# A change to a kernel

A Trainium2 kernel in raw Bass for eight cores. Each change is traced through the code before it is run; then its result is given, and at the end why.

## The inputs

From the reference program:

~~~python
kernel_name = 'mk_seq_preln_d1_jaxref_1024_5c959d'
def setup_inputs(seed: int = 0):
    np.random.seed(seed)
    _w = jnp.asarray
    def _L0_attn_setup():
        import jax, jax.numpy as jnp
        import numpy as np
        B, S, D = (4, 2048, 1024)
        key = jax.random.key(seed)
        k1, k2, k3, k4 = jax.random.split(key, 4)
        scale = 1.0 / np.sqrt(D)
        x = jax.random.normal(k1, (B, S, D), dtype=jnp.float32)
        Wq = jax.random.normal(k2, (D, D), dtype=jnp.float32) * scale
        Wk = jax.random.normal(k3, (D, D), dtype=jnp.float32) * scale
        Wv = jax.random.normal(k4, (D, D), dtype=jnp.float32) * scale
        return {'x': x, 'Wq': Wq, 'Wk': Wk, 'Wv': Wv}
    _L0_attn_in = _L0_attn_setup()
    def _L0_ffn_setup():
        import jax, jax.numpy as jnp
        import numpy as np
        E = 8
        K = 2
        D = 1024
        F = 1024
        B, S = (2, 2048)
        key = jax.random.key(seed)
        ks = jax.random.split(key, 8)
        sc = 1.0 / np.sqrt(D)
        scf = 1.0 / np.sqrt(F)
        return {'x': jax.random.normal(ks[0], (B, S, D), dtype=jnp.float32), 'gate_w': jax.random.normal(ks[1], (D, E), dtype=jnp.float32) * sc, 'sw_gate': jax.random.normal(ks[2], (D, F), dtype=jnp.float32) * sc, 'sw_up': jax.random.normal(ks[3], (D, F), dtype=jnp.float32) * sc, 'sw_down': jax.random.normal(ks[4], (F, D), dtype=jnp.float32) * scf, 'ew_gate': jax.random.normal(ks[5], (E, D, F), dtype=jnp.float32) * sc, 'ew_up': jax.random.normal(ks[6], (E, D, F), dtype=jnp.float32) * sc, 'ew_down': jax.random.normal(ks[7], (E, F, D), dtype=jnp.float32) * scf}
    _L0_ffn_in = _L0_ffn_setup()
    _d = {
        "L0_attn_x": _L0_attn_in["x"],
        "L0_attn_Wq": _L0_attn_in["Wq"],
        "L0_attn_Wk": _L0_attn_in["Wk"],
        "L0_attn_Wv": _L0_attn_in["Wv"],
        "L0_ffn_gate_w": _L0_ffn_in["gate_w"],
        "L0_ffn_sw_gate": _L0_ffn_in["sw_gate"],
        "L0_ffn_sw_up": _L0_ffn_in["sw_up"],
        "L0_ffn_sw_down": _L0_ffn_in["sw_down"],
        "L0_ffn_ew_gate": _L0_ffn_in["ew_gate"],
        "L0_ffn_ew_up": _L0_ffn_in["ew_up"],
        "L0_ffn_ew_down": _L0_ffn_in["ew_down"],
    }
    _x0 = _d["L0_attn_x"]
    _d["L0_attn_x"] = jax.random.normal(jax.random.fold_in(jax.random.key(seed), 1), (8, 4096, 1024), dtype=_x0.dtype)
    del _x0
    return _d
~~~

## The kernel

This version passes the check below. Parts that the changes do not touch are left out, as marked.

~~~python
import contextlib
import numpy as np
import ml_dtypes
import concourse.bass as bass
import concourse.mybir as mybir
from concourse.bass_utils import run_bass_kernel_spmd
F32 = mybir.dt.float32
BF16 = mybir.dt.bfloat16
I32 = mybir.dt.int32
AF = mybir.ActivationFunctionType
OP = mybir.AluOpType
AX = mybir.AxisListType
D = 1024
S = 4096
NBIN = 512
TC = 512
NCH = S // TC
NTT = TC // 128
NE = 8
NXR = 12
BATCHES = ((0, 1, 2, 3), (4, 5, 6), (7,))
NBT = 4 * NTT
NYR = 6
EPS = 1e-5
GR = 256
NGRAN = 2 * S // GR + NE - 1
NPAIR = 15
NSHORT = NGRAN - 2 * NPAIR
PAD = 512
PLACES = []
for _i in range(NPAIR):
    PLACES.append((2 * _i, 4))
    if _i in (1, 3, 4, 6, 8, 9, 11, 13, 14):
        PLACES.append((2 * NPAIR + sum(1 for _p in PLACES if _p[1] == 2), 2))
NPL = len(PLACES)
TILE0 = [sum(_p[1] for _p in PLACES[:_s]) for _s in range(NPL + 1)]
assert 2 * TC * BATCHES[-1][0] > NE * (2 * GR - 1)
MC_K512, MC_EOFF, MC_REV, MC_E8, MC_GI = 0, 8, 16, 24, 32
MC_GH, MC_GL, MC_P, MC_NH = MC_GI + NGRAN, MC_GI + 2 * NGRAN, MC_GI + 3 * NGRAN, MC_GI + 3 * NGRAN + 1
MC_ALL = MC_NH + 1
def _host_consts():
# ... lines 42 to 46 left out
    h = NBIN // 2
    ceven = np.concatenate([Cre[:, :h], Cim[:, :h]], axis=1)
    codd = np.concatenate([Cre[:, h:], Cim[:, h:]], axis=1)
    n = np.arange(D // 2)
    A = (2.0 / D) * np.cos(2 * np.pi * np.outer(perm, n) / D)
    A[0, :] = 1.0 / D
    B = -(2.0 / D) * np.sin(2 * np.pi * np.outer(perm, n) / D)
    B[0, :] = (1.0 / D) * np.cos(np.pi * n)
    def pack(arr, kt):
        f = arr.shape[1]
        return np.ascontiguousarray(
            arr.reshape(kt, 128, f).transpose(1, 0, 2).reshape(128, kt * f))
# ... lines 59 to 84 left out
        "pay0": pay.reshape(128, -1),
        "t1init": t1,
        "zrows": bfa(np.zeros((PAD, D))),
    }
def _events():
    ev = []
    for c in range(NCH):
        s, n = c - 1, c + 1
        a = lambda *pieces: ev.extend((k, c, i) for k, i in pieces)
        b = (lambda *pieces: ev.extend((k, n, i) for k, i in pieces)) if n < NCH else (lambda *pieces: None)
        f = (lambda *pieces: ev.extend((k, s, i) for k, i in pieces)) if c else (lambda *pieces: None)
        r = f if any(s == g[-1] for g in BATCHES) else (lambda *pieces: None)
        ev.append(("begin", c, 0))
        a(("specA", 0))
        f(("inv", 0), ("inv", 1))
        a(("specB", 0))
        f(("nm2", 0), ("inv", 2))
        a(("prod", 0), ("scan", 0), ("g", 0))
        f(("nm2", 1), ("inv", 3))
        a(("specA", 1))
        f(("nm2", 2))
        a(("specB", 1), ("prod", 1), ("specA", 2), ("scan", 1), ("g", 1), ("specB", 2))
        f(("nm2", 3), ("tp2", 0), ("tp2", 1))
        a(("prod", 2), ("specA", 3))
        f(("tp2", 2), ("tp2", 3))
        a(("scan", 2), ("g", 2), ("specB", 3))
        f(("gate", 0))
        a(("prod", 3))
        f(("hid", 0))
        r(("soft", 0))
        a(("scan", 3))
        f(("hid", 1))
        a(("g", 3))
        f(("hid", 2))
        r(("top2", 0))
        if n < NCH:
            b(("st1", 0))
            f(("hid", 3))
            r(("prefix", 0))
            b(("st1", 1), ("nm1", 0))
            f(("hid", 4))
            b(("st1", 2), ("nm1", 1))
            f(("hid", 5))
            r(("place", 0))
            b(("st1", 3), ("nm1", 2))
            f(("hid", 6), ("hid", 7))
            b(("nm1", 3))
            f(("down", 0))
            b(("tp1", 0))
            f(("down", 1))
            b(("tp1", 1))
            f(("down", 2))
            b(("tp1", 2))
            f(("down", 3))
            b(("tp1", 3))
            ev.extend(("scat", i, 0) for i in {4: (0,), 5: (1, 2), 6: (3,)}.get(c, ()))
        else:
            f(("hid", 3))
            a(("inv", 0), ("inv", 1))
            f(("hid", 4), ("prefix", 0))
            a(("nm2", 0))
            f(("hid", 5))
            a(("inv", 2))
            f(("place", 0), ("first", 0))
            a(("nm2", 1), ("inv", 3))
            f(("hid", 6))
            a(("nm2", 2))
            f(("hid", 7))
            a(("nm2", 3))
            f(("down", 0))
            a(("tp2", 0))
            f(("down", 1))
            a(("tp2", 1))
            f(("down", 2))
            a(("tp2", 2))
            f(("down", 3))
            a(("tp2", 3), ("gate", 0))
            ev.extend(("scat", i, 0) for i in (4, 5, 6))
            ev.append(("early", c, 0))
            a(("soft", 0), ("top2", 0), ("hid", 0), ("hid", 1), ("prefix", 0), ("hid", 2), ("place", 0),
              ("scat", 0), ("meta", 0), ("hid", 3), ("meta", 1), ("hid", 4), ("meta", 2), ("hid", 5),
              ("meta", 3), ("hid", 6), ("hid", 7), ("down", 0), ("down", 1), ("down", 2), ("down", 3))
    return ev
EVENTS = _events()
class Tick:
    def __init__(self, sem):
        self.sem = sem
        self.n = 0
    def up(self, instr):
        self.n += 1
        instr.then_inc(self.sem, 1)
        return self.n
def _build():
    nc = bass.Bass("TRN2", target_bir_lowering=False, dynamic_dma_scratch_size=8192)
    x_d = nc.dram_tensor("x", [S, D], F32, kind="ExternalInput")
    y_d = nc.dram_tensor("y", [S + PAD, D], F32, kind="ExternalOutput")
    w_dr = [nc.dram_tensor(nm, [128, 8 * D], F32, kind="ExternalInput")
            for nm in ("wq", "wk", "wv")]
    gw_d = nc.dram_tensor("gw", [D, 8], F32, kind="ExternalInput")
    sw_dr = [nc.dram_tensor(nm, [128, 8 * D], F32, kind="ExternalInput")
             for nm in ("swg", "swu", "swd")]
    ew_dr = [nc.dram_tensor(nm, [NE * 128, 8 * D], F32, kind="ExternalInput")
             for nm in ("ewg", "ewu", "ewd")]
    cst_d = {nm: nc.dram_tensor(nm, list(sh), dt, kind="ExternalInput")
# ... lines 189 to 194 left out
    eb_d = [nc.dram_tensor(nm, [NE * 128, 8 * D], BF16, kind="Internal")
            for nm in ("ebg", "ebu", "ebd")]
    xl_d = nc.dram_tensor("xl", [S + PAD, D], BF16, kind="Internal")
    t1_d = nc.dram_tensor("t1", [NE * S + PAD, 2], I32, kind="Internal")
    stack = contextlib.ExitStack()
    first = contextlib.ExitStack()
    second = contextlib.ExitStack()
    def sbuf(name, cols, dt=BF16, of=stack):
        return of.enter_context(nc.sbuf_tensor(name, [128, cols], dt))
    psum = lambda name, cols: stack.enter_context(nc.psum_tensor(name, [128, cols], F32))
    sem = lambda name: stack.enter_context(nc.semaphore(name))
    IDENT = sbuf("IDENT", 128)
    TRI = sbuf("TRI", 128)
    ONES = sbuf("ONES", 128)
    GW = sbuf("GW", 64)
    METAC = sbuf("METAC", MC_ALL, F32)
    ZERO = sbuf("ZERO", 8, F32)
    PAY = sbuf("PAY", 4 * S // 128, I32)
    IDX = sbuf("IDX", 2 * S // 128, I32)
    TAB0 = sbuf("TAB0", 2 * TILE0[1], I32)
    XLNTB = sbuf("XLNTB", 8 * TC)
    XLN = sbuf("XLN", NTT * D)
    HU = sbuf("HU", 8 * TC)
    SSB = sbuf("SSB", TC)
    STATS = sbuf("STATS", 2 * 12, F32)
    AGGR = sbuf("AGGR", 16, F32)
    VE = sbuf("VE", 8, F32)
    RSTD = sbuf("RSTD", 8, F32)
    SHIFT = sbuf("SHIFT", 8, F32)
    CARRY = sbuf("CARRY", 8, F32)
    RT = [sbuf(f"RT{i}", NBT, F32) for i in range(5)]
    LOG, SECOND, HOT1, HOT2, RANK = (sbuf(nm, NBT * 8, F32) for nm in ("LOG", "SECOND", "HOT1", "HOT2", "RANK"))
    MASK = sbuf("MASK", NBT * 8)
    BASE = sbuf("BASE", NBT * 8 + 8, F32)
    TAKEN = sbuf("TAKEN", 9, F32)
    F8 = sbuf("F8", 8, F32)
    F1 = sbuf("F1", 1, F32)
    FIDX = sbuf("FIDX", 2, I32)
    M_sb = [sbuf(f"M{i}", 8 * D, of=first) for i in range(3)]
    AINV = sbuf("AINV", 4 * NBIN, of=first)
    BINV = sbuf("BINV", 4 * NBIN, of=first)
    XLNTA = sbuf("XLNTA", 8 * TC, of=first)
    KRE = sbuf("KRE", 2 * TC, of=first)
    KIM = sbuf("KIM", 2 * TC, of=first)
    VRE = sbuf("VRE", TC, of=first)
    VIM = sbuf("VIM", TC, of=first)
    QRE = sbuf("QRE", 2 * TC, of=first)
    QIM = sbuf("QIM", 2 * TC, of=first)
    PROD = sbuf("PROD", 8 * TC, of=first)
    MEM = sbuf("MEM", 2 * TC, F32, of=first)
    TMPV = sbuf("TMPV", TC, of=first)
    TMPP = sbuf("TMPP", TC, of=first)
    SH = sbuf("SH", 3 * 8 * D, of=first)
    X = sbuf("X", NXR * D, F32, of=first)
    first.close()
    RING = [sbuf(f"RING{i}", 8 * D, of=second) for i in range(5)]
    MB = [sbuf(f"MB{i}", NGRAN * 8, F32, of=second) for i in range(2)]
    ML = [sbuf(f"ML{i}", NGRAN, F32, of=second) for i in range(8)]
    M8 = [sbuf(f"M8_{i}", 8, F32, of=second) for i in range(6)]
    M1 = [sbuf(f"M1_{i}", 1, F32, of=second) for i in range(2)]
    WIDX = sbuf("WIDX", NGRAN, I32, of=second)
    TI4 = sbuf("TI4", NGRAN, I32, of=second)
    TI2 = sbuf("TI2", NGRAN, I32, of=second)
    TAB = sbuf("TAB", 2 * TILE0[-1], I32, of=second)
    RING.append(sbuf("RING5", 8 * D, of=second))
    XT1 = sbuf("XT1", 8 * TC, of=second)
    YR = [sbuf(f"YR{i}", D, F32, of=second) for i in range(NYR)]
    second.close()
    XT = (XLNTB, XT1)
    PA = psum("PA", 1024)
    PB = psum("PB", 1024)
    PCD = psum("PCD", 1024)
    PE2 = psum("PE2", 512)
    PTR = psum("PTR", 512)
    CH = (PCD[:, 0:512], PCD[:, 512:1024], PE2[:, :])
    PAIR = (PA, PB)
    TP2 = (PA[:, 0:512], PA[:, 512:1024], PB[:, 0:512], PB[:, 512:1024])
    TPX = (PTR[:, :], PE2[:, :])
# ... lines 273 to 280 left out
    t1_out = sem("t1_out")
# ... lines 282 to 288 left out
    pe_tp1 = sem("pe_tp1")
# ... lines 290 to 297 left out
    act_spec = sem("act_spec")
    act_xt1 = sem("act_xt1")
# ... lines 300 to 302 left out
    act_xln1 = sem("act_xln1")
# ... lines 304 to 321 left out
    dve_step = sem("dve_step")
    pool_rs1 = sem("pool_rs1")
    pool_rs2 = sem("pool_rs2")
    pool_g = sem("pool_g")
    pool_step = sem("pool_step")
    def xt(c, tl):
        s = (4 * c + tl) % NXR
        return X[:, s * D:(s + 1) * D]
    def xslot(tt):
        return XLN[:, tt * D:(tt + 1) * D]
    STAGE = ([X[:, (4 + k) * D:(5 + k) * D] for k in range(8)],
             [SH[:, 2 * k * D:2 * (k + 1) * D].bitcast(F32) for k in range(8)],
             [M_sb[2][:, 2 * k * D:2 * (k + 1) * D].bitcast(F32) for k in range(4)]
             + [AINV[:, :].bitcast(F32), BINV[:, :].bitcast(F32)]
             + [XLNTA[:, 2 * k * D:2 * (k + 1) * D].bitcast(F32) for k in range(2)])
    PROJ_PARTS = ((2, 2), (2, 2), (3, 2))
    WPM = ((XLNTB[:, :], HU[:, :]), (SH[:, 16 * D:20 * D], SH[:, 20 * D:24 * D]),
           (X[:, 8 * D:10 * D].bitcast(BF16), X[:, 10 * D:12 * D].bitcast(BF16)))
    TP2L = (PCD[:, 0:512], PCD[:, 512:1024], PE2[:, :], PCD[:, 0:512])
    def batch_of(c):
        i = next(i for i, g in enumerate(BATCHES) if c in g)
        return i, NTT * len(BATCHES[i]), BATCHES[i][0]
    def g_sem(gm):
        cn, m = gm // 4, gm % 4
        return (dve_g3, cn + 1) if m == 3 else (pool_g, cn * 3 + m + 1)
    def n_of(s):
        return PLACES[s][1] * 128
    def tab(s):
        return TAB0[:, :] if s == 0 else TAB[:, 2 * TILE0[s]:2 * TILE0[s + 1]]
    def tensor_prog(pe):
        def chain(out, parts, signal=None, last_needs=None):
            for k, (l, r) in enumerate(parts):
                if last_needs is not None and k == len(parts) - 1:
                    pe.wait_ge(*last_needs)
                i = pe.matmul(out, l, r, start=(k == 0), stop=(k == len(parts) - 1))
            if signal is not None:
                i.then_inc(signal, 1)
        def transposes(bank, tile, signal):
            to = bank.bitcast(BF16)
            for k in range(8):
                i = pe.transpose(to[:, k * 128:(k + 1) * 128],
                                 xslot(tile)[:, k * 128:(k + 1) * 128], IDENT[:, :])
            i.then_inc(signal, 1)
        def spec(cn, m, j):
            q = m * 6 + j
            if q >= 3 or cn:
                pe.wait_ge(act_spec, cn * 24 + q - 2)
            if q == 0:
                pe.wait_ge(act_xt1, cn * 4 + 4)
            w, part = ((1, 0), (1, 1), (0, 0), (2, 0), (2, 1), (0, 1))[j]
            col = (m // 2) * 512 + part * 256 + (m % 2) * 128
            chain(CH[j % 3],
                  [(M_sb[w][:, k * D + col:k * D + col + 128], XLNTA[:, k * TC:(k + 1) * TC])
                   for k in range(8)], pe_spec)
        def inverse(cn, tt):
            if tt == 0 and cn == 0:
                pe.wait_ge(cst_in["a_inv"], 16)
                pe.wait_ge(cst_in["b_inv"], 16)
            if tt == 0:
                pe.wait_ge(act_spec, cn * 24 + 24)
                pe.wait_ge(pool_g, cn * 3 + 3)
                pe.wait_ge(dve_g3, cn + 1)
# ... lines 384 to 390 left out
            for par in range(2):
                chain(pair[:, par * 512:(par + 1) * 512],
# ... lines 393 to 395 left out
                      pe_inv if par else None)
        def hidden(n, fm, wg, wu, src, cols):
            pair = PAIR[fm % 2]
            if fm >= 2:
                pe.wait_ge(act_silu, n - 1)
            chain(pair[:, 0:cols],
                  [(wg[:, k * D + fm * 128:k * D + (fm + 1) * 128], src[:, k * TC:k * TC + cols])
                   for k in range(8)], pe_h)
            if fm >= 2:
                pe.wait_ge(dve_hu, n - 1)
            chain(pair[:, 512:512 + cols],
                  [(wu[:, k * D + fm * 128:k * D + (fm + 1) * 128], src[:, k * TC:k * TC + cols])
                   for k in range(8)], pe_u)
        def down(acc, wd, tl, hu_all):
            for dh in range(2):
                chain(acc[:, dh * 512:(dh + 1) * 512],
                      [(HU[:, k * TC + tl * 128:k * TC + (tl + 1) * 128],
                        wd[:, k * D + dh * 512:k * D + (dh + 1) * 512]) for k in range(8)],
                      pe_down if dh else None, hu_all if dh == 0 else None)
        def tp1(cn, t):
            if not cn and not t:
                pe.wait_ge(cst_in["ident"], 16)
            pe.wait_ge(act_xln1, cn * 4 + t + 1)
            if cn or t:
                pe.wait_ge(act_xt1, cn * 4 + t)
            if t == 0 and cn >= 2:
                pe.wait_ge(dve_logit, cn - 1)
                if cn - 2 == BATCHES[batch_of(cn - 2)[0]][-1]:
                    pe.wait_ge(dve_pos, batch_of(cn - 2)[0] + 1)
            transposes(PTR[:, :], t, pe_tp1)
        for w in range(3):
            for par in range(2):
                if w == 0:
                    pe.wait_ge(cst_in["codd" if par else "ceven"], 16)
                pe.wait_ge(dve_wsum, 8 * w + 4 * (par + 1))
                for dm in range(8):
# ... lines 432 to 434 left out
                    chain(CH[i % 3],
                          [(WPM[w][par][:, k * D + dm * 128:k * D + (dm + 1) * 128],
                            PROD[:, par * 4 * NBIN + k * NBIN:par * 4 * NBIN + (k + 1) * NBIN])
                           for k in range(4)], pe_m)
        for t in range(NTT):
            tp1(0, t)
        pe.wait_ge(cst_in["tri"], 16)
        pe.wait_ge(cst_in["ones"], 16)
        pe.wait_ge(gw_in, 16)
        pe.wait_ge(act_m, 48)
        for kind, c, a in EVENTS:
            if kind == "specA":
                for j in range(3):
                    spec(c, a, j)
            elif kind == "specB":
                for j in range(3, 6):
                    spec(c, a, j)
            elif kind == "inv":
                inverse(c, a)
            elif kind == "tp1":
                tp1(c, a)
            elif kind == "tp2":
                pe.wait_ge(act_xln2, c * 4 + a + 1)
# ... lines 458 to 486 left out
            elif kind == "down":
# ... lines 488 to 491 left out
                else:
                    pe.wait_ge(dve_hu, c * 8 + 7 + a)
                down(PAIR[a % 2], SH[:, 16 * D:24 * D], a, (dve_hu, c * 8 + 8) if a == 0 else None)
        def tpx(s, t):
            i = TILE0[s] + t
            pe.wait_ge(row_in[t], 16 * (sum(1 for p in PLACES[:s] if p[1] > t) + 1))
            if i >= 2:
                pe.wait_ge(act_xtx, i - 1)
            else:
                pe.wait_ge(dve_pos, len(BATCHES))
            transposes(TPX[i % 2], t, pe_tpx)
        for t in range(PLACES[0][1]):
            tpx(0, t)
        for s in range(NPL):
            nt = PLACES[s][1]
            cols = n_of(s)
            for fm in range(8):
                n = NCH * 8 + s * 8 + fm
                if fm < 2:
                    if s == 0:
                        pe.wait_ge(dve_add, NCH * 4 - 1 + fm)
                    elif fm == 1 or PLACES[s - 1][1] == 4:
                        pe.wait_ge(dve_y, TILE0[s - 1] + 2 if fm == 0 else TILE0[s])
                if fm == 0:
                    pe.wait_ge(act_xtx, TILE0[s + 1])
                    pe.wait_ge(ring_in[3 * s % 6], 16 * (s // 2 + 1))
                    pe.wait_ge(ring_in[(3 * s + 1) % 6], 16 * (s // 2 + 1))
                hidden(n, fm, RING[3 * s % 6], RING[(3 * s + 1) % 6], XT[s % 2], cols)
                if s + 1 < NPL and fm >= 8 - PLACES[s + 1][1]:
                    tpx(s + 1, fm - 8 + PLACES[s + 1][1])
            pe.wait_ge(ring_in[(3 * s + 2) % 6], 16 * (s // 2 + 1))
            hu = NCH * 8 + s * 8
            for tl in range(nt):
                last = tl == nt - 1
                acc = PB if last else (PA if tl == 1 else PCD)
                if tl == 0 and s:
                    pe.wait_ge(dve_y, TILE0[s] - 1)
                elif tl == 2:
                    pe.wait_ge(dve_y, TILE0[s] + 1)
                if tl == 0:
                    pe.wait_ge(dve_hu, hu + 7)
                down(acc, RING[(3 * s + 2) % 6], tl, (dve_hu, hu + 8) if tl == 0 else None)
    def scalar_prog(act):
        def xt_copy(dest, bank, t, signal):
            act.copy(out=dest[:, :].rearrange("p (k n) -> p k n", n=TC)[:, :, t * 128:(t + 1) * 128],
                     in_=bank.bitcast(BF16).rearrange("p (k n) -> p k n", n=128)).then_inc(signal, 1)
        def tp1(cn, t):
            act.wait_ge(pe_tp1, cn * 4 + t + 1)
            xt_copy(XLNTA, PTR[:, :], t, act_xt1)
        def norm(cn, t, j, signal):
            act.activation(xslot(t), xt(cn, t), AF.Identity, bias=SHIFT[:, j:j + 1],
                           scale=RSTD[:, j:j + 1]).then_inc(signal, 1)
        def nm1(cn, t):
            if cn >= 2:
                act.wait_ge(pe_tp2, (cn - 2) * 4 + t + 1)
                act.wait_ge(xl_out[t], 16 * (cn - 1))
            elif cn:
                act.wait_ge(pe_tp1, t + 1)
            act.wait_ge(pool_rs1, cn * 4 + t + 1)
            norm(cn, t, t, act_xln1)
        def nm2(cn, t):
            if cn + 1 < NCH:
                act.wait_ge(pe_tp1, (cn + 1) * 4 + t + 1)
            else:
                act.wait_ge(pe_tp2, (cn - 1) * 4 + t + 1)
                act.wait_ge(xl_out[t], 16 * cn)
            act.wait_ge(pool_rs2, cn * 4 + t + 1)
            norm(cn, t, 4 + t, act_xln2)
        def spec_copy(cn, m, j):
            gm = cn * 4 + m
            b = (gm % 2) * TC
            dst = (KRE[:, b:b + TC], KIM[:, b:b + TC], QRE[:, b:b + TC],
                   VRE[:, :], VIM[:, :], QIM[:, b:b + TC])[j]
            act.wait_ge(pe_spec, cn * 24 + m * 6 + j + 1)
            if j == 0 and gm >= 2:
                act.wait_ge(dve_prod, 2 * gm - 2)
            if j == 2 and gm >= 2:
                act.wait_ge(*g_sem(gm - 2))
            if j == 3 and gm >= 1:
                act.wait_ge(dve_prod, 2 * gm)
            act.copy(out=dst, in_=CH[j % 3]).then_inc(act_spec, 1)
        def silu(n, fm, cols):
            act.wait_ge(pe_h, n + 1)
            if n:
                act.wait_ge(dve_hu, n)
            act.activation(SSB[:, 0:cols], PAIR[fm % 2][:, 0:cols], AF.Silu).then_inc(act_silu, 1)
        for i in range(48):
            w, par, dm = i // 16, i // 8 % 2, i % 8
            if i == 32:
                act.wait_ge(dve_wsum, 24)
            if w == 2 and dm % 4 == 3:
                nm1(0, 2 * par + dm // 4)
            act.wait_ge(pe_m, i + 1)
            act.copy(out=M_sb[w][:, dm * D + par * 512:dm * D + (par + 1) * 512],
                     in_=CH[i % 3]).then_inc(act_m, 1)
        for t in range(NTT):
            tp1(0, t)
        for kind, c, a in EVENTS:
            if kind == "specA":
                for j in range(3):
                    spec_copy(c, a, j)
            elif kind == "specB":
                for j in range(3, 6):
                    spec_copy(c, a, j)
            elif kind == "tp1":
                tp1(c, a)
            elif kind == "nm1":
                nm1(c, a)
            elif kind == "nm2":
                nm2(c, a)
            elif kind == "tp2":
                act.wait_ge(pe_tp2, c * 4 + a + 1)
                if a == 0 and c:
                    act.wait_ge(pe_u, c * 8)
                xt_copy(XLNTB, (TP2 if c < NCH - 1 else TP2L)[a], a, act_xt2)
            elif kind == "soft":
                b, nt, _ = batch_of(c)
                act.wait_ge(dve_soft, b + 1)
                act.activation(LOG[:, 0:8 * nt], LOG[:, 0:8 * nt], AF.Exp).then_inc(act_exp, 1)
            elif kind == "hid":
                silu(c * 8 + a, a, TC)
        def tpx(s, t):
            i = TILE0[s] + t
            act.wait_ge(pe_tpx, i + 1)
            if t == 0:
                act.wait_ge(pe_u, NCH * 8 + max(s - 1, 0) * 8)
            if s == 1 and t == 0:
                act.wait_ge(pe_down, NCH * 4)
                for k in range(NXR):
                    act.wait_ge(y_out[k], 16 * ((NCH * NTT - 1 - k) // NXR + 1))
            xt_copy(XT[s % 2], TPX[i % 2], t, act_xtx)
        for t in range(PLACES[0][1]):
            tpx(0, t)
        for s in range(NPL):
            for fm in range(8):
                silu(NCH * 8 + s * 8 + fm, fm, n_of(s))
                if s + 1 < NPL and fm >= 8 - PLACES[s + 1][1]:
                    tpx(s + 1, fm - 8 + PLACES[s + 1][1])
    def spectra(eng, tick, tmp, out, p, q, op, row, done):
        tick.up(eng.tensor_tensor(out, p[0], p[1], OP.mult))
        eng.wait_ge(tick.sem, tick.up(eng.tensor_tensor(tmp, q[0], q[1], OP.mult)))
        if row is not None:
            eng.wait_ge(tick.sem, tick.up(eng.tensor_tensor(out, out, tmp, op)))
            i = eng.tensor_tensor(out[0:1, :], row[0][0:1, :], row[1][0:1, :], OP.mult)
        else:
            i = eng.tensor_tensor(out, out, tmp, op)
        if done is not None:
            i.then_inc(done, 1)
        else:
            eng.wait_ge(tick.sem, tick.up(i))
    def query(eng, tick, tmp, cn, m, done):
        b = ((cn * 4 + m) % 2) * TC
        qre, qim = QRE[:, b:b + TC], QIM[:, b:b + TC]
        mre, mim = MEM[:, 0:TC], MEM[:, TC:2 * TC]
        eng.wait_ge(dve_scan, cn * 4 + m + 1)
        eng.wait_ge(act_spec, cn * 24 + m * 6 + 6)
        spectra(eng, tick, tmp, PROD[:, m * TC:(m + 1) * TC], (mre, qre), (mim, qim), OP.add,
                None if m else (mre, qre), None)
        spectra(eng, tick, tmp, PROD[:, (4 + m) * TC:(5 + m) * TC], (mim, qre), (mre, qim),
                OP.subtract, None if m else (mim, qim), done)
    def vector_prog(v):
        tick = Tick(dve_step)
        def fence(instr):
            v.wait_ge(dve_step, tick.up(instr))
        def w_sums(w):
            for op, par in ((OP.add, 0), (OP.subtract, 1)):
                for k in range(4):
                    if par == 0 and k % 2 == 0:
                        v.wait_ge(proj_in[w][k // 2], PROJ_PARTS[w][k // 2] * 16)
                    v.tensor_tensor(WPM[w][par][:, k * D:(k + 1) * D], STAGE[w][k], STAGE[w][k + 4],
                                    op).then_inc(dve_wsum, 1)
        def stats(x, j, signal):
            o = j % 2 * 12
            tick.up(v.bn_stats(STATS[:, o:o + 6], x[:, 0:512]))
            fence(v.bn_stats(STATS[:, o + 6:o + 12], x[:, 512:1024]))
            fence(v.bn_aggr(AGGR[:, j * 2:(j + 1) * 2], STATS[:, o:o + 12]))
            v.tensor_scalar(VE[:, j:j + 1], AGGR[:, 2 * j + 1:2 * j + 2], EPS, None,
                            OP.add).then_inc(signal, 1)
        def st1(cn, t):
            s = (4 * cn + t) % NXR
            v.wait_ge(x_in[s], 16 * ((4 * cn + t) // NXR + 1))
            stats(xt(cn, t), t, dve_var1)
        def products(cn, m):
            gm = cn * 4 + m
            b = (gm % 2) * TC
            kre, kim = KRE[:, b:b + TC], KIM[:, b:b + TC]
            vre, vim = VRE[:, :], VIM[:, :]
            v.wait_ge(act_spec, cn * 24 + m * 6 + 5)
            if m == 0 and cn:
                v.wait_ge(pe_inv, cn * 4)
            spectra(v, tick, TMPV[:, :], PROD[:, m * TC:(m + 1) * TC], (kre, vre), (kim, vim),
                    OP.subtract, None if m else (kre, vre), dve_prod)
            v.wait_ge(dve_prod, 2 * gm + 1)
            spectra(v, tick, TMPV[:, :], PROD[:, (4 + m) * TC:(5 + m) * TC], (kre, vim), (kim, vre),
                    OP.add, None if m else (kim, vim), dve_prod)
        def scan(cn, m):
            gm = cn * 4 + m
            v.wait_ge(dve_prod, 2 * gm + 2)
            if gm:
                v.wait_ge(*g_sem(gm - 1))
            for im in range(2):
                s = m + 4 * im
# ... lines 694 to 703 left out
        def inv_add(cn, tt):
            x = xt(cn, tt)
            pair = PAIR[tt % 2]
            v.wait_ge(pe_inv, cn * 4 + tt + 1)
            x2 = x.rearrange("p (h n) -> p h n", h=2)
            fence(v.tensor_tensor(x2, x2, pair[:, 0:512].unsqueeze(1).to_broadcast([128, 2, 512]),
                                  OP.add))
            tick.up(v.tensor_tensor(x[:, 0:512], x[:, 0:512], pair[:, 512:1024], OP.add))
            v.tensor_tensor(x[:, 512:1024], x[:, 512:1024], pair[:, 512:1024],
                            OP.subtract).then_inc(dve_inv, 1)
            v.wait_ge(dve_inv, cn * 4 + tt + 1)
            stats(x, 4 + tt, dve_var2)
        def mc(col, n=8):
            return METAC[:, col:col + n]
        def over_tiles(ap, nt):
            return ap.unsqueeze(1).to_broadcast([128, nt, 8])
        def over_experts(ap, nt):
            return ap.unsqueeze(2).to_broadcast([128, nt, 8])
        def te(ap, nt):
            return ap[:, 0:8 * nt].rearrange("p (t e) -> p t e", e=8)
        def logits(c):
            v.wait_ge(pe_gate, c + 1)
            o = (c - batch_of(c)[2]) * 32
            v.tensor_copy(LOG[:, o:o + 32], PTR[:, 0:32]).then_inc(dve_logit, 1)
        def soft(c):
            b, nt, _ = batch_of(c)
            v.wait_ge(dve_logit, c + 1)
            fence(v.tensor_reduce(RT[0][:, 0:nt], te(LOG, nt), AX.X, OP.max))
            v.tensor_tensor(te(LOG, nt), te(LOG, nt), over_experts(RT[0][:, 0:nt], nt),
                            OP.subtract).then_inc(dve_soft, 1)
        def one_hot(vals, top, out, nt):
            rank = te(RANK, nt)
            fence(v.tensor_reduce(top, te(vals, nt), AX.X, OP.max))
            fence(v.tensor_tensor(rank, te(vals, nt), over_experts(top, nt), OP.is_ge))
            fence(v.tensor_tensor(rank, rank, over_tiles(mc(MC_REV), nt), OP.mult))
            fence(v.tensor_reduce(RT[1][:, 0:nt], rank, AX.X, OP.max))
            fence(v.tensor_tensor(te(out, nt), over_tiles(mc(MC_REV), nt),
                                  over_experts(RT[1][:, 0:nt], nt), OP.is_equal))
# ... lines 742 to 781 left out
        def first_place(c):
            o = 8 * NTT * len(BATCHES[batch_of(c)[0]])
            p = METAC[:, MC_P:MC_P + 1]
            fence(v.tensor_scalar(TAKEN[:, 0:8], BASE[:, o:o + 8], 2.0 * GR, None, OP.is_ge))
            fence(v.tensor_tensor_scan(F8[:, :], TAKEN[:, 0:8], ZERO[:, :], 0.0, OP.add, OP.add))
            fence(v.tensor_scalar(F8[:, :], F8[:, :], 1.0, None, OP.is_equal))
            fence(v.tensor_tensor(TAKEN[:, 0:8], TAKEN[:, 0:8], F8[:, :], OP.mult))
            fence(v.tensor_tensor(F8[:, :], TAKEN[:, 0:8], mc(MC_E8), OP.mult))
            fence(v.tensor_reduce(F1[:, :], F8[:, :], AX.X, OP.add))
            tick.up(v.tensor_scalar(FIDX[:, 0:1], F1[:, :], 128.0, p, OP.mult, OP.add))
            v.tensor_scalar(FIDX[:, 1:2], F1[:, :], S / 4.0, p, OP.mult, OP.add).then_inc(dve_first, 1)
        def meta(part):
# ... lines 794 to 796 left out
            EP, XP, EO, PO, RR, IP, IR, T = (ML[i][:, :] for i in range(8))
            def b88(ap, ax):
                return ap.unsqueeze(ax).to_broadcast([128, 8, 8])
            def big(i):
                return MB[i][:, :].rearrange("p (g e) -> p g e", e=8)
            def bg(ap):
                return ap.unsqueeze(2).to_broadcast([128, NGRAN, 8])
            def be(ap):
                return ap.unsqueeze(1).to_broadcast([128, NGRAN, 8])
            if part == 0:
# ... lines 807 to 838 left out
            if part == 3:
# ... lines 840 to 857 left out
                v.tensor_scalar(TI2[:, :], XP, 0.5, p, OP.mult, OP.add).then_inc(dve_meta, 1)
        def hidden(n, fm, cols):
            v.wait_ge(act_silu, n + 1)
            v.wait_ge(pe_u, n + 1)
            v.tensor_tensor(HU[:, fm * TC:fm * TC + cols], SSB[:, 0:cols],
                            PAIR[fm % 2][:, 512:512 + cols], OP.mult).then_inc(dve_hu, 1)
        tick.up(v.memset(ZERO[:, :], 0.0))
        tick.up(v.memset(TAKEN[:, :], 0.0))
# ... lines 866 to 903 left out
        for s in range(NPL):
# ... lines 905 to 907 left out
            for tl in range(nt):
# ... lines 909 to 911 left out
                if i == 0:
                    for k in range(NXR):
                        v.wait_ge(y_out[k], 16 * ((NCH * NTT - 1 - k) // NXR + 1))
                if tl == 0:
                    v.wait_ge(tab_in[s % 3], 16 * (s // 3 + 1))
# ... lines 917 to 920 left out
    def gpsimd_prog(pool):
        tick = Tick(pool_step)
        def rstd(j, var, n, signal):
            pool.wait_ge(var, n)
            pool.wait_ge(pool_step, tick.up(pool.tensor_tensor(
                RSTD[:, j:j + 1], VE[:, j:j + 1], METAC[:, MC_NH:MC_NH + 1], OP.pow)))
            pool.tensor_scalar(SHIFT[:, j:j + 1], AGGR[:, 2 * j:2 * j + 1], RSTD[:, j:j + 1], -1.0,
                               OP.mult, OP.mult).then_inc(signal, 1)
        def cast_expert(i):
            rows = slice((i // 3) * 128, (i // 3 + 1) * 128)
            pool.dma_start(out=eb_d[i % 3][rows, :], in_=ew_dr[i % 3][rows, :]
                           ).then_inc(eb_out[i % 3], 16)
        by4 = t1_d[:, :].rearrange("(r a) w -> r (a w)", a=4)
        by2 = t1_d[:, :].rearrange("(r a) w -> r (a w)", a=2)
        def table(s):
            g, nt = PLACES[s]
            if s >= 3:
                pool.wait_ge(tab_in[s % 3], 16 * (s // 3))
            pool.indirect_dma_start(
                out=tab(s), out_offset=None,
                in_=by4 if nt == 4 else by2,
                in_offset=bass.IndirectOffsetOnAxis(
                    ap=FIDX[:, 1:2] if s == 0 else (TI4 if nt == 4 else TI2)[:, g:g + 1], axis=0)
            ).then_inc(tab_in[s % 3], 16)
        def rows(s):
            pool.wait_ge(tab_in[s % 3], 16 * (s // 3 + 1))
            for t in range(PLACES[s][1]):
                if s:
                    pool.wait_ge(pe_tpx, TILE0[s])
                pool.indirect_dma_start(
                    out=xslot(t), out_offset=None, in_=xl_d[:, :],
                    in_offset=bass.IndirectOffsetOnAxis(
                        ap=tab(s)[:, 2 * t:2 * t + 1], axis=0)
                ).then_inc(row_in[t], 16)
        def matrix(s, kind):
            q = 3 * s + kind
            if q >= 6:
# ... lines 958 to 962 left out
                pool.wait_ge(ring_in[q % 6], 16 * (q // 6))
            g = PLACES[s][0]
            pool.indirect_dma_start(
                out=RING[q % 6][:, :], out_offset=None, in_=eb_d[kind][:, :],
                in_offset=bass.IndirectOffsetOnAxis(
                    ap=FIDX[:, 0:1] if s == 0 else WIDX[:, g:g + 1], axis=0)
            ).then_inc(ring_in[q % 6], 16)
        pool.dma_start(out=GW[:, :].rearrange("p (k e) -> p k e", e=8),
                       in_=gw_d[:, :].rearrange("(k p) e -> p k e", p=128)).then_inc(gw_in, 16)
        pool.wait_ge(cst_in["metac"], 16)
        for t in range(NTT):
            rstd(t, dve_var1, t + 1, pool_rs1)
        cast = 0
        for kind, c, a in EVENTS:
            if kind == "begin" and c == 0:
                pool.wait_ge(pe_m, 32)
                pool.wait_ge(dve_wsum, 16)
                for i in range(3):
                    pool.dma_start(out=SH[:, i * 8 * D:(i + 1) * 8 * D], in_=sw_dr[i][:, :]
                                   ).then_inc(sh_in[i], 16)
            elif kind == "st1":
                rstd(a, dve_var1, c * 4 + a + 1, pool_rs1)
            elif kind == "inv":
                rstd(4 + a, dve_var2, c * 4 + a + 1, pool_rs2)
            elif kind == "g" and a < 3:
                query(pool, tick, TMPP[:, :], c, a, pool_g)
                cast_expert(c * 3 + a)
            elif kind == "scat":
                pool.wait_ge(dve_pos, batch_of(c)[0] + 1)
                if c == 0:
                    pool.wait_ge(cst_in["t1init"], 16)
                for j in range(c * 8, c * 8 + 8):
                    pool.indirect_dma_start(
                        out=t1_d[:, :],
                        out_offset=bass.IndirectOffsetOnAxis(ap=IDX[:, j:j + 1], axis=0),
                        in_=PAY[:, 2 * j:2 * j + 2], in_offset=None).then_inc(t1_out, 16)
            elif kind == "early":
                pool.wait_ge(dve_first, 1)
                pool.wait_ge(t1_out, 16 * 8 * c)
                table(0)
                pool.wait_ge(pe_inv, NCH * 4)
                for i in range(3):
                    pool.wait_ge(eb_out[i], 16 * NE)
                matrix(0, 0)
                matrix(0, 1)
                pool.wait_ge(pe_tp2, NCH * 4)
                for t in range(NTT):
                    pool.wait_ge(xl_out[t], 16 * NCH)
                rows(0)
# ... lines 1012 to 1014 left out
        matrix(1, 1)
        pool.wait_ge(t1_out, 16 * 8 * NCH)
        table(1)
        table(2)
# ... lines 1019 to 1021 left out
        for k in range(NXR):
            pool.wait_ge(y_out[k], 16 * ((NCH * NTT - 1 - k) // NXR + 1))
        matrix(1, 2)
        for s in range(NPL):
            if s + 2 < NPL:
                rows(s + 2)
                matrix(s + 2, 0)
                matrix(s + 2, 1)
            for tl in range(PLACES[s][1]):
                i = TILE0[s] + tl
                if tl == 0 and s:
# ... lines 1033 to 1048 left out
    def sync_prog(sp):
        def load(nm, dst):
            sp.dma_start(out=dst, in_=cst_d[nm][:, :]).then_inc(cst_in[nm], 16)
        def x_load(c, tl):
            i = 4 * c + tl
            if i >= NXR:
                sp.wait_ge(y_out[i % NXR], 16 * (i // NXR))
            sp.dma_start(out=xt(c, tl), in_=x_d[c * TC + tl * 128:c * TC + (tl + 1) * 128, :]
                         ).then_inc(x_in[i % NXR], 16)
# ... lines 1058 to 1085 left out
        for tl in range(NTT):
            x_load(0, tl)
        sp.wait_ge(dve_wsum, 8)
        for tl in range(NTT):
            x_load(1, tl)
        for nm, dst in (("tri", TRI), ("ones", ONES), ("pay0", PAY)):
# ... lines 1092 to 1111 left out
        for k in range(NXR):
            sp.wait_ge(y_out[k], 16 * ((NCH * NTT - 1 - k) // NXR + 1))
    with nc.Block() as block:
        block.tensor(tensor_prog)
# ... lines 1116 to 1121 left out
_NC_CACHE = None
def kernel(L0_attn_x, L0_attn_Wq, L0_attn_Wk, L0_attn_Wv, L0_ffn_gate_w,
# ... lines 1124 to 1126 left out
    if _NC_CACHE is None:
        _NC_CACHE = _build()
# ... lines 1129 to 1131 left out
    def blocks(w):
        w = np.asarray(w, dtype=np.float32)
        n = w.shape[0] if w.ndim == 3 else 1
        return np.ascontiguousarray(
            w.reshape(n, 8, 128, D).transpose(0, 2, 1, 3).reshape(n * 128, 8 * D))
# ... lines 1137 to 1154 left out
~~~

## The check

Each version is built for the chip and then run in the instruction-level simulator with its race detector on. The run must end, and the outputs must be finite and agree with the reference within bounds. A version can fail by a data race, a semaphore race, a deadlock, NaN or inf, wrong values, a read of memory that it has not written, or a refusal by the build. The simulator fills memory that was never written with NaN and refuses most reads of bytes that still belong to an earlier tile. The race detector takes semaphore waits and drains, with what follows from them, as order. Queue order serves between TensorE's matmuls and transposes, except in the row-tile case below; on another engine it does not order a compute instruction's write after an earlier compute instruction's read, whatever the distance. It also counts as data races, when nothing orders them, two engines on one PSUM bank and 32-partition quadrant, reads included; two matmuls from different row tiles of one tiling mode into one bank and quadrant; and two Pool instructions in which different Q7 cores both read or both write the same 16 partitions, the cores being counted from each operand's start partition. A wait on an engine's compute instruction covers its earlier compute instructions. Most reads of SBUF or PSUM bytes last written under another tensor's name are refused, padding included.

## Change 1, to the kernel above

~~~diff
--- before.py
+++ after.py
@@ -18,8 +18,8 @@
 NTT = TC // 128
 NE = 8
 NXR = 12
-BATCHES = ((0, 1, 2, 3), (4, 5, 6), (7,))
-NBT = 4 * NTT
+BATCHES = ((0, 1, 2), (3, 4, 5), (6, 7))
+NBT = 3 * NTT
 NYR = 6
 EPS = 1e-5
 GR = 256
@@ -88,82 +88,121 @@
     }
 def _events():
     ev = []
+    waiting = []
     for c in range(NCH):
         s, n = c - 1, c + 1
         a = lambda *pieces: ev.extend((k, c, i) for k, i in pieces)
         b = (lambda *pieces: ev.extend((k, n, i) for k, i in pieces)) if n < NCH else (lambda *pieces: None)
         f = (lambda *pieces: ev.extend((k, s, i) for k, i in pieces)) if c else (lambda *pieces: None)
         r = f if any(s == g[-1] for g in BATCHES) else (lambda *pieces: None)
+        def scatter(count):
+            ev.extend(waiting[:count])
+            del waiting[:count]
+        per = 2 if n == NCH else 1
         ev.append(("begin", c, 0))
+        if c == 0:
+            a(("specA", 0))
+            b(("st1", 0), ("st1", 1), ("nm1", 0))
+            a(("specB", 0), ("prod", 0), ("scan", 0), ("g", 0))
+            b(("st1", 2), ("nm1", 1))
+            a(("specA", 1))
+            b(("st1", 3), ("nm1", 2))
+            a(("specB", 1), ("prod", 1))
+            b(("nm1", 3))
+            a(("specA", 2), ("scan", 1), ("g", 1), ("specB", 2), ("prod", 2), ("specA", 3), ("scan", 2),
+              ("g", 2), ("specB", 3))
+            b(("tp1", 0), ("tp1", 1), ("tp1", 2), ("tp1", 3))
+            a(("prod", 3), ("scan", 3), ("g", 3))
+            continue
         a(("specA", 0))
+        scatter(per)
         f(("inv", 0), ("inv", 1))
         a(("specB", 0))
         f(("nm2", 0), ("inv", 2))
-        a(("prod", 0), ("scan", 0), ("g", 0))
+        a(("prod", 0), ("scan", 0))
+        scatter(per)
+        a(("g", 0))
         f(("nm2", 1), ("inv", 3))
         a(("specA", 1))
         f(("nm2", 2))
-        a(("specB", 1), ("prod", 1), ("specA", 2), ("scan", 1), ("g", 1), ("specB", 2))
+        scatter(per)
+        a(("specB", 1), ("prod", 1), ("specA", 2), ("scan", 1), ("g", 1))
+        scatter(per)
+        a(("specB", 2))
         f(("nm2", 3), ("tp2", 0), ("tp2", 1))
         a(("prod", 2), ("specA", 3))
         f(("tp2", 2), ("tp2", 3))
-        a(("scan", 2), ("g", 2), ("specB", 3))
+        a(("scan", 2), ("g", 2))
+        scatter(per)
+        a(("specB", 3))
         f(("gate", 0))
         a(("prod", 3))
         f(("hid", 0))
-        r(("soft", 0))
+        if n < NCH:
+            r(("soft", 0))
         a(("scan", 3))
         f(("hid", 1))
         a(("g", 3))
+        scatter(per)
         f(("hid", 2))
-        r(("top2", 0))
         if n < NCH:
             b(("st1", 0))
             f(("hid", 3))
-            r(("prefix", 0))
             b(("st1", 1), ("nm1", 0))
+            scatter(per)
+            r(("top2", 0))
             f(("hid", 4))
             b(("st1", 2), ("nm1", 1))
+            scatter(per)
             f(("hid", 5))
-            r(("place", 0))
             b(("st1", 3), ("nm1", 2))
-            f(("hid", 6), ("hid", 7))
+            scatter(per)
+            f(("hid", 6))
+            r(("prefix", 0))
+            f(("hid", 7))
             b(("nm1", 3))
+            scatter(per)
             f(("down", 0))
             b(("tp1", 0))
+            r(("place", 0))
+            if s == BATCHES[-2][-1]:
+                f(("first", 0))
             f(("down", 1))
             b(("tp1", 1))
+            scatter(per)
             f(("down", 2))
             b(("tp1", 2))
+            scatter(per)
             f(("down", 3))
             b(("tp1", 3))
-            ev.extend(("scat", i, 0) for i in {4: (0,), 5: (1, 2), 6: (3,)}.get(c, ()))
+            if any(s == g[-1] for g in BATCHES):
+                waiting.extend(("scat", i, j) for g in BATCHES if g[-1] == s for i in g for j in range(8))
         else:
             f(("hid", 3))
             a(("inv", 0), ("inv", 1))
-            f(("hid", 4), ("prefix", 0))
+            f(("hid", 4))
             a(("nm2", 0))
+            scatter(per)
             f(("hid", 5))
-            a(("inv", 2))
-            f(("place", 0), ("first", 0))
-            a(("nm2", 1), ("inv", 3))
+            a(("inv", 2), ("nm2", 1), ("inv", 3))
             f(("hid", 6))
             a(("nm2", 2))
+            scatter(per)
             f(("hid", 7))
             a(("nm2", 3))
             f(("down", 0))
+            scatter(len(waiting))
             a(("tp2", 0))
             f(("down", 1))
             a(("tp2", 1))
             f(("down", 2))
             a(("tp2", 2))
             f(("down", 3))
-            a(("tp2", 3), ("gate", 0))
-            ev.extend(("scat", i, 0) for i in (4, 5, 6))
-            ev.append(("early", c, 0))
-            a(("soft", 0), ("top2", 0), ("hid", 0), ("hid", 1), ("prefix", 0), ("hid", 2), ("place", 0),
-              ("scat", 0), ("meta", 0), ("hid", 3), ("meta", 1), ("hid", 4), ("meta", 2), ("hid", 5),
-              ("meta", 3), ("hid", 6), ("hid", 7), ("down", 0), ("down", 1), ("down", 2), ("down", 3))
+            a(("tp2", 3), ("gate", 0), ("early", 0), ("soft", 0), ("hid", 0), ("hid", 1), ("top2", 0),
+              ("hid", 2), ("prefix", 0), ("hid", 3), ("place", 0))
+            ev.extend(("scat", i, j) for i in BATCHES[-1] for j in range(8))
+            a(("hid", 4), ("meta", 0), ("hid", 5), ("hid", 6), ("meta", 1), ("hid", 7), ("down", 0),
+              ("meta", 2), ("down", 1), ("down", 2), ("meta", 3), ("down", 3))
     return ev
 EVENTS = _events()
 class Tick:
@@ -337,6 +376,8 @@
     PROJ_PARTS = ((2, 2), (2, 2), (3, 2))
     WPM = ((XLNTB[:, :], HU[:, :]), (SH[:, 16 * D:20 * D], SH[:, 20 * D:24 * D]),
            (X[:, 8 * D:10 * D].bitcast(BF16), X[:, 10 * D:12 * D].bitcast(BF16)))
+    TP1 = (PCD[:, 0:512], PCD[:, 512:1024], PE2[:, :], PTR[:, :])
+    TP1F = (PA[:, 0:512], PA[:, 512:1024], PB[:, 0:512], PTR[:, :])
     TP2L = (PCD[:, 0:512], PCD[:, 512:1024], PE2[:, :], PCD[:, 0:512])
     def batch_of(c):
         i = next(i for i, g in enumerate(BATCHES) if c in g)
@@ -368,7 +409,7 @@
                 pe.wait_ge(act_spec, cn * 24 + q - 2)
             if q == 0:
                 pe.wait_ge(act_xt1, cn * 4 + 4)
-            w, part = ((1, 0), (1, 1), (0, 0), (2, 0), (2, 1), (0, 1))[j]
+            w, part = ((1, 0), (1, 1), (2, 0), (2, 1), (0, 0), (0, 1))[j]
             col = (m // 2) * 512 + part * 256 + (m % 2) * 128
             chain(CH[j % 3],
                   [(M_sb[w][:, k * D + col:k * D + col + 128], XLNTA[:, k * TC:(k + 1) * TC])
@@ -416,13 +457,15 @@
             if not cn and not t:
                 pe.wait_ge(cst_in["ident"], 16)
             pe.wait_ge(act_xln1, cn * 4 + t + 1)
-            if cn or t:
-                pe.wait_ge(act_xt1, cn * 4 + t)
-            if t == 0 and cn >= 2:
+            if cn and t == 0:
+                pe.wait_ge(act_spec, cn * 24)
+            if cn >= 1 and t == 3:
+                pe.wait_ge(act_xt1, cn * 4)
+            if cn >= 2 and t == 3:
                 pe.wait_ge(dve_logit, cn - 1)
                 if cn - 2 == BATCHES[batch_of(cn - 2)[0]][-1]:
                     pe.wait_ge(dve_pos, batch_of(cn - 2)[0] + 1)
-            transposes(PTR[:, :], t, pe_tp1)
+            transposes((TP1 if cn else TP1F)[t], t, pe_tp1)
         for w in range(3):
             for par in range(2):
                 if w == 0:
@@ -517,7 +560,7 @@
                     pe.wait_ge(ring_in[3 * s % 6], 16 * (s // 2 + 1))
                     pe.wait_ge(ring_in[(3 * s + 1) % 6], 16 * (s // 2 + 1))
                 hidden(n, fm, RING[3 * s % 6], RING[(3 * s + 1) % 6], XT[s % 2], cols)
-                if s + 1 < NPL and fm >= 8 - PLACES[s + 1][1]:
+                if 0 < s < NPL - 1 and fm >= 8 - PLACES[s + 1][1]:
                     tpx(s + 1, fm - 8 + PLACES[s + 1][1])
             pe.wait_ge(ring_in[(3 * s + 2) % 6], 16 * (s // 2 + 1))
             hu = NCH * 8 + s * 8
@@ -531,13 +574,15 @@
                 if tl == 0:
                     pe.wait_ge(dve_hu, hu + 7)
                 down(acc, RING[(3 * s + 2) % 6], tl, (dve_hu, hu + 8) if tl == 0 else None)
+                if s == 0:
+                    tpx(1, tl)
     def scalar_prog(act):
         def xt_copy(dest, bank, t, signal):
             act.copy(out=dest[:, :].rearrange("p (k n) -> p k n", n=TC)[:, :, t * 128:(t + 1) * 128],
                      in_=bank.bitcast(BF16).rearrange("p (k n) -> p k n", n=128)).then_inc(signal, 1)
         def tp1(cn, t):
             act.wait_ge(pe_tp1, cn * 4 + t + 1)
-            xt_copy(XLNTA, PTR[:, :], t, act_xt1)
+            xt_copy(XLNTA, (TP1 if cn else TP1F)[t], t, act_xt1)
         def norm(cn, t, j, signal):
             act.activation(xslot(t), xt(cn, t), AF.Identity, bias=SHIFT[:, j:j + 1],
                            scale=RSTD[:, j:j + 1]).then_inc(signal, 1)
@@ -560,14 +605,14 @@
         def spec_copy(cn, m, j):
             gm = cn * 4 + m
             b = (gm % 2) * TC
-            dst = (KRE[:, b:b + TC], KIM[:, b:b + TC], QRE[:, b:b + TC],
-                   VRE[:, :], VIM[:, :], QIM[:, b:b + TC])[j]
+            dst = (KRE[:, b:b + TC], KIM[:, b:b + TC], VRE[:, :], VIM[:, :],
+                   QRE[:, b:b + TC], QIM[:, b:b + TC])[j]
             act.wait_ge(pe_spec, cn * 24 + m * 6 + j + 1)
             if j == 0 and gm >= 2:
                 act.wait_ge(dve_prod, 2 * gm - 2)
-            if j == 2 and gm >= 2:
+            if j == 4 and gm >= 2:
                 act.wait_ge(*g_sem(gm - 2))
-            if j == 3 and gm >= 1:
+            if j == 2 and gm >= 1:
                 act.wait_ge(dve_prod, 2 * gm)
             act.copy(out=dst, in_=CH[j % 3]).then_inc(act_spec, 1)
         def silu(n, fm, cols):
@@ -625,8 +670,11 @@
         for s in range(NPL):
             for fm in range(8):
                 silu(NCH * 8 + s * 8 + fm, fm, n_of(s))
-                if s + 1 < NPL and fm >= 8 - PLACES[s + 1][1]:
+                if 0 < s < NPL - 1 and fm >= 8 - PLACES[s + 1][1]:
                     tpx(s + 1, fm - 8 + PLACES[s + 1][1])
+            if s == 0:
+                for t in range(NTT):
+                    tpx(1, t)
     def spectra(eng, tick, tmp, out, p, q, op, row, done):
         tick.up(eng.tensor_tensor(out, p[0], p[1], OP.mult))
         eng.wait_ge(tick.sem, tick.up(eng.tensor_tensor(tmp, q[0], q[1], OP.mult)))
@@ -670,13 +718,15 @@
         def st1(cn, t):
             s = (4 * cn + t) % NXR
             v.wait_ge(x_in[s], 16 * ((4 * cn + t) // NXR + 1))
+            if cn:
+                v.wait_ge(pool_rs1, (cn - 1) * 4 + t + 1)
             stats(xt(cn, t), t, dve_var1)
         def products(cn, m):
             gm = cn * 4 + m
             b = (gm % 2) * TC
             kre, kim = KRE[:, b:b + TC], KIM[:, b:b + TC]
             vre, vim = VRE[:, :], VIM[:, :]
-            v.wait_ge(act_spec, cn * 24 + m * 6 + 5)
+            v.wait_ge(act_spec, cn * 24 + m * 6 + 4)
             if m == 0 and cn:
                 v.wait_ge(pe_inv, cn * 4)
             spectra(v, tick, TMPV[:, :], PROD[:, m * TC:(m + 1) * TC], (kre, vre), (kim, vim),
@@ -981,6 +1031,7 @@
                     pool.dma_start(out=SH[:, i * 8 * D:(i + 1) * 8 * D], in_=sw_dr[i][:, :]
                                    ).then_inc(sh_in[i], 16)
             elif kind == "st1":
+                pool.wait_ge(act_xln1, (c - 1) * 4 + a + 1)
                 rstd(a, dve_var1, c * 4 + a + 1, pool_rs1)
             elif kind == "inv":
                 rstd(4 + a, dve_var2, c * 4 + a + 1, pool_rs2)
@@ -991,14 +1042,13 @@
                 pool.wait_ge(dve_pos, batch_of(c)[0] + 1)
                 if c == 0:
                     pool.wait_ge(cst_in["t1init"], 16)
-                for j in range(c * 8, c * 8 + 8):
-                    pool.indirect_dma_start(
-                        out=t1_d[:, :],
-                        out_offset=bass.IndirectOffsetOnAxis(ap=IDX[:, j:j + 1], axis=0),
-                        in_=PAY[:, 2 * j:2 * j + 2], in_offset=None).then_inc(t1_out, 16)
+                j = c * 8 + a
+                pool.indirect_dma_start(
+                    out=t1_d[:, :], out_offset=bass.IndirectOffsetOnAxis(ap=IDX[:, j:j + 1], axis=0),
+                    in_=PAY[:, 2 * j:2 * j + 2], in_offset=None).then_inc(t1_out, 16)
             elif kind == "early":
                 pool.wait_ge(dve_first, 1)
-                pool.wait_ge(t1_out, 16 * 8 * c)
+                pool.wait_ge(t1_out, 16 * 8 * BATCHES[-1][0])
                 table(0)
                 pool.wait_ge(pe_inv, NCH * 4)
                 for i in range(3):
~~~

### Trace

1. The hunks in order.
- `BATCHES` becomes (0,1,2),(3,4,5),(6,7) and `NBT` 12, which sizes RT, LOG, MASK and BASE.
- `_events` gets a special chunk 0 (st1/nm1/tp1 of chunk 1 earlier), single-column `scat` events through `waiting`, and new places for top2, prefix, place, first and meta.
- `TP1` and `TP1F` are new bank lists (PCD, PE2, PTR; PA, PB, PTR).
- `spec` reorders j to K, K, V, V, Q, Q.
- PE `tp1` has new waits and banks.
- `tpx(1, t)` moves from the hidden loop of s=0 to its down loop; ACT follows.
- ACT `tp1` and `spec_copy` follow; `st1` gains a `pool_rs1` wait; `products` waits for +4.
- Pool gets an `act_xln1` wait at st1, one scatter per event, and a changed `t1_out` count in early.

2. Sizes. The assertion is 2·512·6 = 6144 > 8·511 = 4088, which holds. LOG has 96 columns; the largest batch has 12 tiles, and 8·12 = 96. `logits` offset for c=2 is 64, ending at 96. For c=5 `o` is again 64, and for c=7 it is 32. BASE has 104 columns, and `first_place` with c=5 reads 96:104. All fit.

3. First place. Is an expert with 512 rows certain? After six chunks 6144 choices over 8 experts cannot all be below 512. `table(0)` waits `t1_out` 16·8·6 = 768. `first` is emitted at c=6, where s=5 = `BATCHES[-2][-1]`, right after place.

4. Scatter count. Batch 0 puts 24 events into `waiting` at the end of c=3, and batch 1 puts 24 at the end of c=6. `scatter(len(waiting))` at c=7 empties the list before `early`. The 16 columns of chunks 6 and 7 come after `early` and after place. So exactly 48 scatters precede the 768 wait, and no later increment can meet it. Columns are c·8+a, 0..63, each used once. `rows(0)` waits for `tab_in` before the later scatters enter t1, so table(0)'s read is over by then.

5. Spec order. PE list (1,0),(1,1),(2,0),(2,1),(0,0),(0,1) meets dst KRE, KIM, VRE, VIM, QRE, QIM: consistent. `products` needs K and V, j=0..3, and waits cn·24+6m+4. `query` still waits +6. V is single: the write at j=2 waits `dve_prod` 2·gm, covering both products of gm−1; j=3 follows on ACT. Q is double: j=4 waits for `g_sem(gm - 2)`.
   Does j=2, now in specA, wait for something later? specA 1 follows prod 0, specA 2 follows prod 1, specA 3 follows prod 2, and specA 0 of the next chunk follows prod 3, in chunk 0's list too. specB 2 follows g 0, and specB 0 of a next chunk follows g 2. Every wait points backward in the event list.

6. tp1 for chunk 0. Banks are PA low, PA high, PB low, PTR: four banks, so the dropped `act_xt1` waits protect nothing there. ACT reads the same list. The next use of those banks comes after `spec(0,0,0)`, which waits `act_xt1` 4.

7. tp1 for chunk 1. At t=0 PE waits `act_spec` 24: every ACT read of PCD and PE2 is done. t=1 and t=2 use the other two of those banks, covered by the same wait. At t=3 it waits `act_xt1` 4, so PTR from chunk 0 is read. Then spec(1,0,0) waits `act_xt1` 8, and PCD and PE2 may be written again.
   XLNTA: chunk 1's copies follow transposes that PE issues after specB 3, and the Trainium skill's TensorE page says MATMULs start and complete in program order, so the spec reads are over.

8. tp1 for a middle chunk, cn=4, at c=3, s=2. PTR holds the logits of chunk 2 and the routing sums. Is the later `dve_pos` wait late enough and early enough? t=0..2 use PCD and PE2; t=3 waits `dve_logit` 3 and `dve_pos` 1. Event order is tp1 0, place, tp1 1, tp1 2, tp1 3, so place stands before the waiting transpose. That prefix sits in PTR rests on unprinted PE lines; the old code's `dve_pos` wait before its PTR write agrees with it. For cn=7, s=5: `dve_pos` 2, same order.

9. Chunk 0 early stats. DVE `st1(1,0)` stands before prod 0 and waits `x_in[4]` 16 and `pool_rs1` 1. Sync issues x_load(1) after `dve_wsum` 8, when STAGE[0] in slots 4..11 has been consumed. Pool waits `act_xln1` 1, produced in the projection phase by `nm1(0, 0)`, then `dve_var1` 5. ACT `nm1(1,0)` waits `pe_tp1` 1 and `pool_rs1` 5, then overwrites XLN slot 0, whose transpose is done. The new waits order VE and AGGR against Pool's reads, and RSTD and SHIFT against ACT's read. STATS halves are fenced by bn_aggr. No cycle: each wait is on an earlier event.

10. Last chunk. PE keeps its order of hid 3, inv 0, inv 1, hid 4, hid 5, inv 2, inv 3, hid 6. s=6 ends no batch, so removing r pieces from that branch loses nothing. After gate 7: soft, top2, prefix, place, in dependency order; LOG's columns for chunks 6 and 7 are 0:64. meta 0..3 all follow place; their internals are left out.

11. tpx(1). PLACES[0] and PLACES[1] both have 4 tiles, so `range(NTT)` on ACT equals PE's four calls. PE: i=4 waits `act_xtx` 3, whose copy frees PTR; i=5 waits 4 and uses PE2. Downs use PCD, PA, PCD, PB, none of them PTR or PE2. ACT does its eight silus, then four copies, so `act_xtx` reaches 8 for hidden of s=1.
    Could Pool block? `rows(2)` waits `pe_tpx` 8, now after down 3 of s=0. Down 2 waits `dve_y` 1; DVE's first six outputs have their own YR buffers with NYR = 6, so those four tiles need no store from Pool. Then rows(2) proceeds and the y stores follow. `rows(1)` is on unprinted lines, but needs only `pe_tpx` 4, from the initial four calls.
    XT1's first write still waits `pe_down` 32 and all `y_out`.

12. Weighing. No fault was found in buffers, counts or order. The riskiest new access is the PTR transpose at t=3 against the routing sums, closed by `pe.wait_ge(dve_pos, batch_of(cn - 2)[0] + 1)`; next is PCD under tp1, closed by `pe.wait_ge(act_spec, cn * 24)`. What remains is risk in the left-out PE, DVE and sync event handlers. The forecast is a pass.

Verdict before the run: it passes the check (chance of passing: 77 in 100).

### Result

The version passed the check.

## Why change 1 passed

A near version failed with a data race:

~~~text
RaceCondition: Single-core race (core 0)
WRITE(AGGR) without proper synchronization with prior op READ(AGGR) which is Pool instruction #7, but this WRITE is only synchronized with Pool instructions through #4.
Prior Instruction I-15226 :  PL TensorScalarPtr out=[dt.float32@SHIFT_set:[[8, 128], [1, 1]]] in=[dt.float32@AGGR_set:[[16, 128], [1, 1]], dt.float32@RSTD_set:[[8, 128], [1, 1]], -1] op0=AluOpType.mult reverse0=False op1=AluOpType.mult reverse1=False apply_transpose=False is_tensor_scalar_addr=False is_scalar_tensor_tensor=False is_tensor_tensor_scan=False negate_second_output=False  update:S[pool_rs1]++1
[cut]
~~~

From that version to this one:

~~~diff
--- before.py
+++ after.py
@@ -719,4 +719,6 @@
             s = (4 * cn + t) % NXR
             v.wait_ge(x_in[s], 16 * ((4 * cn + t) // NXR + 1))
+            if cn:
+                v.wait_ge(pool_rs1, (cn - 1) * 4 + t + 1)
             stats(xt(cn, t), t, dve_var1)
         def products(cn, m):
@@ -1030,4 +1032,5 @@
                                    ).then_inc(sh_in[i], 16)
             elif kind == "st1":
+                pool.wait_ge(act_xln1, (c - 1) * 4 + a + 1)
                 rstd(a, dve_var1, c * 4 + a + 1, pool_rs1)
             elif kind == "inv":
~~~

The most fragile place is the new chunk 0 list, where `b(("st1", 0), ("st1", 1), ("nm1", 0))` stands before `prod 0`. AGGR, VE, RSTD and SHIFT have one column set per tile and norm, reused by every chunk, so chunk 1's statistics overwrite the columns that Pool's `rstd` reads for chunk 0.

In the kernel before the change, `st1` came after `scan 3`, whose `v.wait_ge(*g_sem(gm - 1))` waits for Pool's third `query`; the check lets that cover the earlier `rstd` work. The `act_spec` wait in `products` gives the same order, because ACT's spectrum copies come after its `nm1` waits on `pool_rs1`. At the new position, before `prod 0`, neither wait has been met.

The near version lacked `v.wait_ge(pool_rs1, (cn - 1) * 4 + t + 1)`. Its message names a WRITE of AGGR against a Pool READ, instruction #7, with order only through #4. The reader is the `tensor_scalar` in `rstd` that writes SHIFT and raises `pool_rs1`. The writer is cut from the message; in the printed code only the `bn_aggr` in `stats` writes AGGR, and only `st1` calls it for the columns of this reader.

The wait on `pool_rs1` covers that read and the earlier VE read. `pool.wait_ge(act_xln1, (c - 1) * 4 + a + 1)` does the same for ACT's reads of RSTD and SHIFT. Removing only one of the two was not run. The deciding rule is the check's: only waits and drains, with what follows from them, order different engines.

On a chip. No chip run of this version is shown, and a pass in the simulator leaves that open.

The trace in hindsight. The forecast was right. Step 9 decided it: it says "the new waits order VE and AGGR against Pool's reads, and RSTD and SHIFT against ACT's read", whose first part holds the pair in the near version's message, AGGR against a Pool read. Step 8 rested on left-out lines for what lies in PTR and where `dve_pos` rises; step 10 on the insides of `meta`; step 11 on `rows(1)` and the YR handling. The pass settles these doubts for the simulator only. Step 9 did not name the old protections, the `act_spec` wait in `products` and the `g_sem` wait in `scan`.

To carry over. When a producer is moved earlier in an event list, check for each reused column which wait on the old path ordered its rewrite after the other engine's read, and whether an explicit wait replaces it at the new position.
